# A change to a kernel

A Trainium2 kernel in Tile for eight cores. Each change is traced through the code before it is run; then its result is given, and at the end why.

## The inputs

From the reference program:

~~~python
kernel_name = 'mk_seq_preln_d1_jaxref_r4_2655cb'
~~~

The reference program's inputs, by name, type and shape, before any split over the cores:

~~~text
L0_attn_x: bfloat16 [8, 1024, 256]
L0_attn_W_dt: bfloat16 [256, 256]
L0_attn_b_dt: bfloat16 [256]
L0_attn_W_B: bfloat16 [8, 256]
L0_attn_W_C: bfloat16 [8, 256]
L0_attn_A_log: bfloat16 [256, 8]
L0_attn_D_param: bfloat16 [256]
L0_ffn_gate_w: bfloat16 [15, 256]
L0_ffn_fc1_w: bfloat16 [15, 512, 256]
L0_ffn_fc1_b: bfloat16 [15, 512]
L0_ffn_geglu_mult: bfloat16 [15, 256]
L0_ffn_fc2_w: bfloat16 [15, 256, 256]
L0_ffn_fc2_b: bfloat16 [15, 256]
L0_ffn_s_fc1_w: bfloat16 [1024, 256]
L0_ffn_s_fc1_b: bfloat16 [1024]
L0_ffn_s_geglu_mult: bfloat16 [512]
L0_ffn_s_fc2_w: bfloat16 [256, 512]
L0_ffn_s_fc2_b: bfloat16 [256]
~~~

## The kernel

This version passes the check below.

~~~python
import concourse.tile as tile
from concourse import mybir
from concourse import bass
from concourse.masks import make_identity, make_upper_triangular
from contextlib import ExitStack
AF = mybir.ActivationFunctionType
OP = mybir.AluOpType
F32 = mybir.dt.float32
BF = mybir.dt.bfloat16
AX = mybir.AxisListType
L, D, N, E, F, FS = 1024, 256, 8, 15, 256, 512
NT = L // 128
CH = [(0, 256), (256, 256), (512, 256), (768, 128), (896, 128)]
LD = [(0, 256), (256, 256), (512, 256), (768, 256)]
GRP = [0, 0, 1, 1]
CAP = [160, 128]
GTOK = [512, 384]
NCH = len(CH)
def input_shard_spec():
    return {"L0_attn_x": (("core_a", "core_b", "hbm"), None, None)}
def kernel(tc, ins, outs):
    nc = tc.nc
    out = outs[0]
    ins = {k: (v[:, :, :] if len(v.shape) == 3 else v[:, :] if len(v.shape) == 2 else v[:]) for k, v in ins.items()}
    x = ins["L0_attn_x"]
    with ExitStack() as es:
        cp = es.enter_context(tc.sbuf_pool(name="const", bufs=1))
        sm = es.enter_context(tc.sbuf_pool(name="small", bufs=4))
        rt = es.enter_context(tc.sbuf_pool(name="route", bufs=2))
        ps = es.enter_context(tc.psum_pool(name="psmm", bufs=4))
        pa = es.enter_context(tc.psum_pool(name="psacc", bufs=2))
        p2 = es.enter_context(tc.psum_pool(name="pssm", bufs=1))
        dr = es.enter_context(tc.tile_pool(name="dram", bufs=1, space=bass.MemoryType.DRAM))
        pl_ = es.enter_context(tc.psum_pool(name="pstl", bufs=1))
        wk = es.enter_context(tc.sbuf_pool(name="wk", bufs=2))
        nc.scalar.preload_act_table_set("softplus")
        xs = cp.tile([128, NT, D], BF, name="xs")
        for g in range(2):
            js = slice(g * 4, (g + 1) * 4)
            nc.sync.dma_start(out=xs[:, js], in_=x[0, g * 512:(g + 1) * 512].rearrange("(j p) d -> p j d", p=128))
        wbc = cp.tile([32, D], BF, name="wbc")
        wdt = cp.tile([128, 2, D], BF, name="wdt")
        ve = cp.tile([4, 128], BF, name="ve")
        alog = cp.tile([128, 2, N], BF, name="alog")
        nc.scalar.dma_start(out=wdt[:], in_=ins["L0_attn_W_dt"].rearrange("(h p) d -> p h d", p=128))
        nc.scalar.dma_start(out=wbc[0:8, :], in_=ins["L0_attn_W_B"])
        nc.scalar.dma_start(out=wbc[8:16, :], in_=ins["L0_attn_W_C"])
        nc.scalar.dma_start(out=wbc[16:31, :], in_=ins["L0_ffn_gate_w"])
        nc.scalar.dma_start(out=ve[0:2, :], in_=ins["L0_attn_b_dt"].rearrange("(h p) -> h p", p=128))
        nc.scalar.dma_start(out=ve[2:4, :], in_=ins["L0_attn_D_param"].rearrange("(h p) -> h p", p=128))
        nc.scalar.dma_start(out=alog[:], in_=ins["L0_attn_A_log"].rearrange("(h p) n -> p h n", p=128))
        ident = cp.tile([128, 128], BF, name="ident")
        make_identity(nc, ident[:])
        tri = cp.tile([128, 128], BF, name="tri")
        make_upper_triangular(nc, tri[:], val=1.0, diag=False)
        ones = cp.tile([128, 128], BF, name="ones")
        nc.gpsimd.memset(ones[:], 1.0)
        mhalf = cp.tile([128, NT], F32, name="mhalf")
        nc.gpsimd.memset(mhalf[:], -0.5)
        c_, r_ = (0.1 + 0.001) / 2, (0.1 - 0.001) / 2
        kt = 0.5 / (r_ + 1e-8)
        cb = cp.tile([128, 1], F32, name="cb")
        nc.gpsimd.memset(cb[:], -c_ * kt)
        ioE = cp.tile([128, E], F32, name="ioE")
        for e in range(E):
            nc.gpsimd.memset(ioE[:, e:e + 1], float(e))
        zt = cp.tile([128, 512], BF, name="zt")
        nc.gpsimd.memset(zt[:], 0.0)
        pwm = ps.tile([128, 512], F32, name="pwm", tag="mm")
        for i in range(14):
            nc.tensor.matmul(pwm[:], lhsT=zt[:, 0:128], rhs=zt[:], start=True, stop=True)
        mv = cp.tile([128, NT, 2], F32, name="mv")
        rstd = cp.tile([128, NT], F32, name="rstd")
        xln = rt.tile([128, NT, D], BF, name="xln", tag="xn", bufs=1)
        xlnT = cp.tile([128, 2, L], BF, name="xlnT")
        wdtT = cp.tile([128, 2, D], BF, name="wdtT")
        wbcT = cp.tile([128, 2, 32], BF, name="wbcT")
        bcT = cp.tile([16, L], BF, name="bcT")
        bcd = dr.tile([16, L], BF, name="bcd")
        dt = cp.tile([128, 2, L], F32, name="dt")
        vf = cp.tile([128, 4], F32, name="vf")
        pt = ps.tile([128, 4], BF, name="pv", tag="mm")
        nc.tensor.transpose(pt[:], ve[:], ident[0:4, 0:4])
        nc.vector.tensor_copy(vf[:], pt[:])
        pt = ps.tile([128, 2, D], BF, name="pt", tag="mm")
        for h in range(2):
            for g in range(2):
                nc.tensor.transpose(pt[:, h, g * 128:(g + 1) * 128], wdt[:, g, h * 128:(h + 1) * 128], ident[:])
        nc.scalar.copy(wdtT[:], pt[:])
        pt = ps.tile([128, 2, 32], BF, name="pt", tag="mm")
        for h in range(2):
            nc.tensor.transpose(pt[:, h, 0:31], wbc[0:31, h * 128:(h + 1) * 128], ident[0:31, 0:31])
        nc.scalar.copy(wbcT[:, :, 0:31], pt[:, :, 0:31])
        sp = None
        for g in range(2):
            js = slice(g * 4, (g + 1) * 4)
            sl = slice(g * 512, (g + 1) * 512)
            for j in range(g * 4, (g + 1) * 4):
                st = sm.tile([128, 6], F32, name="st")
                nc.vector.bn_stats(st[:], xs[:, j, :])
                nc.vector.bn_aggr(mv[:, j, :], st[:])
            nc.vector.tensor_scalar(out=rstd[:, js], in0=mv[:, js, 1], scalar1=1e-5, scalar2=None, op0=OP.add)
            nc.gpsimd.tensor_tensor(out=rstd[:, js], in0=rstd[:, js], in1=mhalf[:, js], op=OP.pow)
            for j in range(g * 4, (g + 1) * 4):
                nc.vector.tensor_scalar(out=xln[:, j, :], in0=xs[:, j, :], scalar1=mv[:, j, 0:1], scalar2=rstd[:, j:j + 1],
                                        op0=OP.subtract, op1=OP.mult)
            pt = ps.tile([128, 2, 512], BF, name="pt", tag="mm")
            for h in range(2):
                for jj in range(4):
                    nc.tensor.transpose(pt[:, h, jj * 128:(jj + 1) * 128], xln[:, g * 4 + jj, h * 128:(h + 1) * 128], ident[:])
            nc.vector.tensor_copy(xlnT[:, 0, sl], pt[:, 0])
            nc.scalar.copy(xlnT[:, 1, sl], pt[:, 1])
            pb = pa.tile([16, 512], F32, name="pb", tag="acc")
            for h in range(2):
                nc.tensor.matmul(pb[:], lhsT=wbcT[:, h, 0:16], rhs=xlnT[:, h, sl], start=h == 0, stop=h == 1)
            nc.vector.tensor_copy(bcT[:, sl], pb[:])
            nc.sync.dma_start(out=bcd[:, sl], in_=bcT[:, sl])
            for h in range(2):
                pz = ps.tile([128, 512], F32, name="pz", tag="mm")
                for k in range(2):
                    nc.tensor.matmul(pz[:], lhsT=wdtT[:, k, h * 128:(h + 1) * 128], rhs=xlnT[:, k, sl], start=k == 0, stop=k == 1)
                sp = nc.scalar.activation(out=dt[:, h, sl], in_=pz[:], func=AF.Softplus, bias=vf[:, h:h + 1])
        As = cp.tile([128, 2, N], F32, name="As")
        Ar = cp.tile([128, 2, N], F32, name="Ar")
        dtx = cp.tile([128, 2, L], BF, name="dtx")
        with tc.issue_after(sp.ins):
            nc.scalar.activation(out=As[:], in_=alog[:], func=AF.Tanh, scale=0.5 / (5.0 + 1e-8))
            nc.scalar.activation(out=As[:], in_=As[:], func=AF.Exp, scale=10.0)
            kA = -0.5 / (8.0 + 1e-8)
            nc.vector.tensor_scalar(out=Ar[:], in0=As[:], scalar1=kA, scalar2=None, op0=OP.mult)
            for g in range(2):
                sl = slice(g * 512, (g + 1) * 512)
                nc.scalar.activation(out=dt[:, :, sl], in_=dt[:, :, sl], func=AF.Tanh, scale=kt, bias=cb[:])
                nc.vector.tensor_scalar(out=dt[:, :, sl], in0=dt[:, :, sl], scalar1=r_ / 0.5, scalar2=c_, op0=OP.mult, op1=OP.add)
                nc.vector.tensor_tensor(out=dtx[:, :, sl], in0=dt[:, :, sl], in1=xlnT[:, :, sl], op=OP.mult)
        dgD = cp.tile([128, 2, 128], BF, name="dgD")
        for h in range(2):
            nc.gpsimd.tensor_scalar(out=dgD[:, h, :], in0=ident[:], scalar1=vf[:, 2 + h:3 + h], scalar2=None, op0=OP.mult)
        def load_bc(c):
            t0, TC = LD[c]
            sl = slice(t0, t0 + TC)
            BB = wk.tile([128, N, TC], BF, name="BB")
            CC = wk.tile([128, N, TC], BF, name="CC")
            nc.sync.dma_start(out=BB[:], in_=bcd[0:8, sl].partition_broadcast(128))
            i = nc.sync.dma_start(out=CC[:], in_=bcd[8:16, sl].partition_broadcast(128))
            return BB, CC, i
        bc = [load_bc(0), load_bc(1)]
        vl = cp.tile([102, 128], BF, name="vl")
        b2 = cp.tile([16, D], BF, name="b2")
        s1T = cp.tile([128, 2, 2 * FS], BF, name="s1T")
        s2T = cp.tile([128, 4, D], BF, name="s2T")
        w1T = cp.tile([128, E, 2, 2 * F], BF, name="w1T")
        w2T = cp.tile([128, E, 2, D], BF, name="w2T")
        xsds, ysds = [], []
        for g in range(2):
            xsds.append(dr.tile([E * CAP[g] + GTOK[g], D], BF, name=f"xsd{g}"))
            ysds.append(dr.tile([E * CAP[g] + GTOK[g], D], BF, name=f"ysd{g}"))
        def zero(g):
            rows = E * CAP[g] // 120 // 2
            return nc.sync.dma_start(out=xsds[g][0:E * CAP[g], :].rearrange("(p j r) d -> p j (r d)", p=120, r=2),
                                     in_=zt[0:120].unsqueeze(1).to_broadcast([120, rows, 512]))
        with tc.issue_after(bc[1][2].ins):
            nc.sync.dma_start(out=vl[0:60, :], in_=ins["L0_ffn_fc1_b"].rearrange("e (q p) -> (e q) p", p=128))
            nc.sync.dma_start(out=vl[60:90, :], in_=ins["L0_ffn_geglu_mult"].rearrange("e (q p) -> (e q) p", p=128))
            nc.sync.dma_start(out=vl[90:98, :], in_=ins["L0_ffn_s_fc1_b"].rearrange("(q p) -> q p", p=128))
            nc.sync.dma_start(out=vl[98:102, :], in_=ins["L0_ffn_s_geglu_mult"].rearrange("(q p) -> q p", p=128))
            nc.sync.dma_start(out=b2[0:15, :], in_=ins["L0_ffn_fc2_b"])
            nc.sync.dma_start(out=b2[15:16, :], in_=ins["L0_ffn_s_fc2_b"].rearrange("(a d) -> a d", a=1))
            zl = zero(0)
            nc.sync.dma_start_transpose(out=s1T[:], in_=ins["L0_ffn_s_fc1_w"])
            nc.sync.dma_start_transpose(out=s2T[:], in_=ins["L0_ffn_s_fc2_w"])
        def weights(e0, e1):
            for e in range(e0, e1):
                nc.sync.dma_start_transpose(out=w1T[:, e], in_=ins["L0_ffn_fc1_w"][e])
                i = nc.sync.dma_start_transpose(out=w2T[:, e], in_=ins["L0_ffn_fc2_w"][e])
            return i
        with tc.issue_after(zl.ins):
            wi = weights(0, 5)
        vlf = cp.tile([128, 102], F32, name="vlf")
        ptv = ps.tile([128, 102], BF, name="ptv", tag="mm")
        nc.tensor.transpose(ptv[:], vl[:], ident[0:102, 0:102])
        nc.vector.tensor_copy(vlf[:], ptv[:])
        x2 = cp.tile([128, NT, D], F32, name="x2")
        xn = rt.tile([128, NT, D], BF, name="xn", bufs=1)
        x2nT = cp.tile([128, 2, L], BF, name="x2nT")
        hprev = [None, None]
        mv2 = cp.tile([128, NT, 2], F32, name="mv2")
        rs2 = cp.tile([128, NT], F32, name="rs2")
        das, dbs, hhs, hcs, pys = {}, {}, {}, {}, {}
        def da(c, h):
            t0, TC = LD[c]
            sl = slice(t0, t0 + TC)
            d = wk.tile([128, N * TC], F32, name="da", bufs=4)
            v = d[:].rearrange("p (s n t) -> p s n t", s=2, n=N) if c == 3 else d[:].rearrange("p (s n t) -> p s n t", s=1, n=N)
            for n in range(N):
                nc.scalar.activation(out=v[:, :, n, :], in_=dt[:, h, sl].rearrange("p (s t) -> p s t", s=v.shape[1]), func=AF.Tanh, scale=Ar[:, h, n:n + 1])
            nc.scalar.activation(out=d[:], in_=d[:], func=AF.Exp, scale=8.0 / 0.5)
            das[c, h] = v
            if c == 3:
                das[4, h] = v[:, 1:2]
        def dbx(c, h):
            t0, TC = LD[c]
            sl = slice(t0, t0 + TC)
            d = wk.tile([128, N * TC], BF, name="db")
            if c == 3:
                v = d[:].rearrange("p (s n t) -> p s n t", s=2, n=N)
                for i in range(2):
                    nc.vector.tensor_tensor(out=v[:, i], in0=bc[c][0][:, :, i * 128:(i + 1) * 128],
                                            in1=dtx[:, h, t0 + i * 128:t0 + (i + 1) * 128].unsqueeze(1).to_broadcast([128, N, 128]), op=OP.mult)
                dbs[4, h] = v[:, 1:2]
            else:
                v = d[:].rearrange("p (s n t) -> p s n t", s=1, n=N)
                nc.vector.tensor_tensor(out=v[:, 0], in0=bc[c][0][:], in1=dtx[:, h, sl].unsqueeze(1).to_broadcast([128, N, TC]), op=OP.mult)
            dbs[c, h] = v
        def scan(c, h):
            TC = CH[c][1]
            a, b = das[c, h][:, 0], dbs[c, h][:, 0]
            if c > 0:
                t8 = sm.tile([128, N], F32, name="t8")
                nc.vector.tensor_tensor(out=t8[:], in0=a[:, :, 0], in1=hprev[h][:], op=OP.mult)
                nc.vector.tensor_tensor(out=b[:, :, 0], in0=b[:, :, 0], in1=t8[:], op=OP.add)
            nc.vector.memset(a[:, :, 0:1], 0.0)
            hh = wk.tile([128, N, TC], BF, name="hh", bufs=2)
            nc.vector.tensor_tensor_scan(out=hh[:].rearrange("p n t -> p (n t)"), data0=a.rearrange("p n t -> p (n t)"),
                                         data1=b.rearrange("p n t -> p (n t)"), initial=0.0, op0=OP.mult, op1=OP.add)
            if c < NCH - 1:
                hl = sm.tile([128, N], BF, name=f"hl{h}")
                nc.vector.tensor_copy(hl[:], hh[:, :, TC - 1])
                hprev[h] = hl
            hhs[c, h] = hh
        def hcm(c, h, eng):
            TC = CH[c][1]
            CC = bc[min(c, 3)][1]
            o = 128 if c == 4 else 0
            hc = wk.tile([128, N, TC], BF, name=f"hc{h}", bufs=1)
            eng.tensor_tensor(out=hc[:], in0=hhs[c, h][:], in1=CC[:, :, o:o + TC], op=OP.mult)
            hcs[c, h] = hc
        def ymm(c):
            t0, TC = CH[c]
            J, j0 = TC // 128, t0 // 128
            py = p2.tile([128, J, D], F32, name="py", tag="sm")
            for jj in range(J):
                j = j0 + jj
                for h in range(2):
                    o = py[:, jj, h * 128:(h + 1) * 128]
                    nc.tensor.matmul(o, lhsT=xlnT[:, h, j * 128:(j + 1) * 128], rhs=dgD[:, h, :], start=True, stop=False)
                    nc.tensor.matmul(o, lhsT=ident[:], rhs=xs[:, j, h * 128:(h + 1) * 128], start=False, stop=False)
                    for n in range(N):
                        nc.tensor.matmul(o, lhsT=hcs[c, h][:, n, jj * 128:(jj + 1) * 128], rhs=ident[:], start=False, stop=n == N - 1)
            nc.scalar.copy(x2[:, j0:j0 + J, :], py[:])
            pys[c] = py
        def bn(c):
            t0, TC = CH[c]
            J, j0 = TC // 128, t0 // 128
            for jj in range(J):
                st = sm.tile([128, 6], F32, name="st")
                nc.vector.bn_stats(st[:], pys[c][:, jj, :])
                nc.vector.bn_aggr(mv2[:, j0 + jj, :], st[:])
            js = slice(j0, j0 + J)
            nc.vector.tensor_scalar(out=rs2[:, js], in0=mv2[:, js, 1], scalar1=1e-5, scalar2=None, op0=OP.add)
            nc.gpsimd.tensor_tensor(out=rs2[:, js], in0=rs2[:, js], in1=mhalf[:, js], op=OP.pow)
        plrs = {}
        def norm(c):
            t0, TC = CH[c]
            J, j0 = TC // 128, t0 // 128
            for jj in range(J):
                j = j0 + jj
                nc.vector.tensor_scalar(out=xn[:, j, :], in0=pys[c][:, jj, :], scalar1=mv2[:, j, 0:1], scalar2=rs2[:, j:j + 1], op0=OP.subtract, op1=OP.mult)
            pt = ps.tile([128, 2, TC], BF, name="pt", tag="mm")
            for jj in range(J):
                for h in range(2):
                    nc.tensor.transpose(pt[:, h, jj * 128:(jj + 1) * 128], xn[:, j0 + jj, h * 128:(h + 1) * 128], ident[:])
            nc.scalar.copy(x2nT[:, :, t0:t0 + TC], pt[:])
            plr = p2.tile([128, 2, J, 16], F32, name="plr", tag="sm")
            plrs[c] = plr
            for jj in range(J):
                j = j0 + jj
                for h in range(2):
                    nc.tensor.matmul(plr[:, 0, jj, 0:E], lhsT=x2nT[:, h, j * 128:(j + 1) * 128], rhs=wbcT[:, h, 16:31], start=h == 0, stop=h == 1)
        mkb = cp.tile([128, NT, E], BF, name="mkb")
        RT = {}
        def route1(c):
            t0, TC = CH[c]
            J, j0 = TC // 128, t0 // 128
            dense = c == NCH - 1
            plr = plrs[c]
            lg = rt.tile([128, J, E], F32, name="lg")
            nc.vector.tensor_copy(lg[:], plr[:, 0, :, 0:E])
            m8 = rt.tile([128, J, 8], F32, name="m8")
            ix = rt.tile([128, J, 8], mybir.dt.uint32, name="ix")
            for jj in range(J):
                nc.vector.max(m8[:, jj, :], lg[:, jj, :])
                nc.vector.max_index(ix[:, jj, :], m8[:, jj, :], lg[:, jj, :])
            ixf = rt.tile([128, J, 3], F32, name="ixf")
            nc.vector.tensor_copy(ixf[:], ix[:, :, 0:3])
            M = rt.tile([128, J, 3, E], F32, name="M")
            sh4 = [128, J, 3, E]
            nc.vector.tensor_tensor(out=M[:], in0=ioE[:].unsqueeze(1).unsqueeze(1).to_broadcast(sh4),
                                    in1=ixf[:].unsqueeze(3).to_broadcast(sh4), op=OP.is_equal)
            mk = rt.tile([128, J, E], F32, name="mk")
            nc.vector.tensor_reduce(out=mk[:], in_=M[:].rearrange("p j k e -> p j e k"), axis=AX.X, op=OP.add)
            RT[c] = dict(lg=lg, m8=m8, M=M, mk=mk)
            if not dense:
                first = CH[GRP.index(GRP[c])][0] // 128
                nc.vector.tensor_copy(mkb[:, j0:j0 + J, :], mk[:])
                for jj in range(J):
                    j = j0 + jj
                    for i in range(first, j):
                        nc.tensor.matmul(plr[:, 1, jj, 0:E], lhsT=ones[:], rhs=mkb[:, i, :], start=i == first, stop=False)
                    nc.tensor.matmul(plr[:, 1, jj, 0:E], lhsT=tri[:], rhs=mkb[:, j, :], start=j == first, stop=True)
        def route2(c):
            t0, TC = CH[c]
            J, j0 = TC // 128, t0 // 128
            g = GRP[c]
            sh4 = [128, J, 3, E]
            sh3 = [128, J, E]
            rk = rt.tile([128, J, E], F32, name="rk")
            nc.vector.scalar_tensor_tensor(out=rk[:], in0=ioE[:].unsqueeze(1).to_broadcast(sh3), scalar=float(CAP[g]), in1=plrs[c][:, 1, :, 0:E], op0=OP.mult, op1=OP.add)
            t4 = rt.tile([128, J, 3, E], F32, name="t4")
            nc.vector.tensor_tensor(out=t4[:], in0=RT[c]["M"][:], in1=rk[:].unsqueeze(2).to_broadcast(sh4), op=OP.mult)
            posf = rt.tile([128, J, 3], F32, name="posf")
            nc.vector.tensor_reduce(out=posf[:], in_=t4[:], axis=AX.X, op=OP.add)
            posu = rt.tile([128, J * 3], mybir.dt.uint32, name="posu", bufs=4)
            nc.vector.tensor_copy(posu[:], posf[:].rearrange("p j k -> p (j k)"))
            RT[c]["posu"] = posu
        def scatter(c):
            t0, TC = CH[c]
            J, j0 = TC // 128, t0 // 128
            g = GRP[c]
            for jj in range(J):
                for k in range(3):
                    i = jj * 3 + k
                    sc = nc.gpsimd.indirect_dma_start(out=xsds[g][:, :], out_offset=bass.IndirectOffsetOnAxis(ap=RT[c]["posu"][:, i:i + 1], axis=0),
                                                      in_=xn[:, j0 + jj, :], in_offset=None).ins
                    tc.declare_no_dep(sc, group=f"sc{g}", reason="the scatters write distinct rows")
                    tc.add_to_no_dep_group(f"sc{g}", sc)
        def route3(c):
            t0, TC = CH[c]
            J, j0 = TC // 128, t0 // 128
            dense = c == NCH - 1
            lg, m8, M, mk = (RT[c][k] for k in ("lg", "m8", "M", "mk"))
            sh4 = [128, J, 3, E]
            sh3 = [128, J, E]
            df = rt.tile([128, J, E], F32, name="df")
            nc.vector.tensor_tensor(out=df[:], in0=lg[:], in1=m8[:, :, 0:1].to_broadcast(sh3), op=OP.subtract)
            ex = rt.tile([128, J, E], F32, name="ex")
            th = rt.tile([128, J, E], F32, name="th")
            nc.scalar.activation(out=th[:], in_=df[:], func=AF.Tanh, scale=0.5)
            dn = rt.tile([128, J, E], F32, name="dn")
            nc.vector.tensor_scalar(out=dn[:], in0=th[:], scalar1=-1.0, scalar2=1.0, op0=OP.mult, op1=OP.add)
            nc.vector.reciprocal(dn[:], dn[:])
            nc.vector.scalar_tensor_tensor(out=ex[:], in0=th[:], scalar=1.0, in1=dn[:], op0=OP.add, op1=OP.mult)
            z = rt.tile([128, J], F32, name="z")
            nc.vector.tensor_reduce(out=z[:], in_=ex[:], axis=AX.X, op=OP.add)
            nc.vector.tensor_tensor(out=ex[:], in0=ex[:], in1=mk[:], op=OP.mult)
            s3 = rt.tile([128, J], F32, name="s3")
            nc.vector.tensor_reduce(out=s3[:], in_=ex[:], axis=AX.X, op=OP.add)
            nc.vector.scalar_tensor_tensor(out=s3[:], in0=z[:], scalar=1e-20, in1=s3[:], op0=OP.mult, op1=OP.add)
            nc.vector.reciprocal(s3[:], s3[:])
            comb = rt.tile([128, J, 16], BF, name="comb")
            nc.vector.memset(comb[:, :, 15:16], 1.0)
            nc.vector.tensor_tensor(out=ex[:], in0=ex[:], in1=s3[:].unsqueeze(2).to_broadcast(sh3), op=OP.mult)
            nc.vector.tensor_copy(comb[:, :, 0:E], ex[:])
            w = ex
            if not dense:
                t5 = rt.tile([128, J, 3, E], F32, name="t5")
                nc.vector.tensor_tensor(out=t5[:], in0=M[:], in1=ex[:].unsqueeze(2).to_broadcast(sh4), op=OP.mult)
                w = rt.tile([128, J, 3], F32, name="w", bufs=4)
                nc.vector.tensor_reduce(out=w[:], in_=t5[:], axis=AX.X, op=OP.add)
            ptc = ps.tile([16, TC], BF, name="ptc", tag="mm")
            for jj in range(J):
                nc.tensor.transpose(ptc[:, jj * 128:(jj + 1) * 128], comb[:, jj, :], ident[:])
            cbT = rt.tile([16, TC], BF, name="cbT", bufs=4)
            nc.vector.tensor_copy(cbT[:], ptc[:])
            RT[c].update(w=w, cbT=cbT)
        def fold(e, eng):
            for q in range(2):
                m = vlf[:, 60 + 2 * e + q:61 + 2 * e + q]
                if eng is nc.scalar:
                    nc.scalar.activation(out=w2T[:, e, q, :], in_=w2T[:, e, q, :], func=AF.Copy, scale=m)
                else:
                    eng.tensor_scalar(out=w2T[:, e, q, :], in0=w2T[:, e, q, :], scalar1=m, scalar2=None, op0=OP.mult)
        def fold_s():
            for q in range(4):
                nc.vector.tensor_scalar(out=s2T[:, q, :], in0=s2T[:, q, :], scalar1=vlf[:, 98 + q:99 + q], scalar2=None, op0=OP.mult)
        def gate(a, ge, px, b, dve, xb):
            if dve:
                nc.vector.scalar_tensor_tensor(out=a, in0=px, scalar=b, in1=ge, op0=OP.add, op1=OP.mult)
            else:
                nc.scalar.activation(out=xb, in_=px, func=AF.Identity, bias=b)
        def shared(c, R, dve=True):
            t0, TC = CH[c]
            J, j0 = TC // 128, t0 // 128
            sl = slice(t0, t0 + TC)
            a = wk.tile([128, 4, TC], BF, name="as")
            for q2 in range(2):
                pg = ps.tile([128, 2, TC], F32, name="pg", tag="mm")
                px = ps.tile([128, 2, TC], F32, name="px", tag="mm")
                for i in range(2):
                    q = q2 * 2 + i
                    for k in range(2):
                        nc.tensor.matmul(pg[:, i, :], lhsT=s1T[:, k, FS + q * 128:FS + (q + 1) * 128], rhs=x2nT[:, k, sl], start=k == 0, stop=k == 1)
                for i in range(2):
                    q = q2 * 2 + i
                    for k in range(2):
                        nc.tensor.matmul(px[:, i, :], lhsT=s1T[:, k, q * 128:(q + 1) * 128], rhs=x2nT[:, k, sl], start=k == 0, stop=k == 1)
                ge = wk.tile([128, 2, TC], BF, name="ge")
                xb = wk.tile([128, 2, TC], BF, name="xb") if not dve else ge
                for i in range(2):
                    q = q2 * 2 + i
                    nc.scalar.activation(out=ge[:, i, :], in_=pg[:, i, :], func=AF.Gelu, bias=vlf[:, 94 + q:95 + q])
                    gate(a[:, q, :], ge[:, i, :], px[:, i, :], vlf[:, 90 + q:91 + q], dve, xb[:, i, :])
                if not dve:
                    nc.gpsimd.tensor_tensor(out=a[:, q2 * 2:q2 * 2 + 2, :], in0=ge[:], in1=xb[:], op=OP.mult)
            pc = pa.tile([128, J, D], F32, name="pc", tag="acc")
            for jj in range(J):
                nc.tensor.matmul(pc[:, jj, :], lhsT=R["cbT"][:, jj * 128:(jj + 1) * 128], rhs=b2[:], start=True, stop=False)
                for q in range(4):
                    nc.tensor.matmul(pc[:, jj, :], lhsT=a[:, q, jj * 128:(jj + 1) * 128], rhs=s2T[:, q, :], start=False, stop=q == 3)
            js = slice(j0, j0 + J)
            nc.vector.tensor_tensor(out=x2[:, js, :], in0=pc[:], in1=x2[:, js, :], op=OP.add)
        NE = [3, 5]
        def xload(g):
            ne = NE[g]
            for e0 in range(0, E, ne):
                xT = wk.tile([128, 2, ne * CAP[g]], BF, name=f"xT{g}", tag="xT", bufs=2)
                nc.sync.dma_start_transpose(out=xT[:], in_=xsds[g][e0 * CAP[g]:(e0 + ne) * CAP[g], :])
                yield xT
        def experts(g, xts):
            C = CAP[g]
            ne = NE[g]
            tail = C - 128
            for e0 in range(0, E, ne):
                xT = next(xts)
                ysb = wk.tile([128, ne, D], BF, name="ysb")
                if tail:
                    pt2 = pl_.tile([128, D], F32, name="pt2", tag="tl")
                for e in range(e0, e0 + ne):
                    o = (e - e0) * C
                    pg = ps.tile([128, 2, C], F32, name="pg", tag="mm")
                    px = ps.tile([128, 2, C], F32, name="px", tag="mm")
                    for q in range(2):
                        for k in range(2):
                            nc.tensor.matmul(pg[:, q, :], lhsT=w1T[:, e, k, F + q * 128:F + (q + 1) * 128], rhs=xT[:, k, o:o + C], start=k == 0, stop=k == 1)
                    for q in range(2):
                        for k in range(2):
                            nc.tensor.matmul(px[:, q, :], lhsT=w1T[:, e, k, q * 128:(q + 1) * 128], rhs=xT[:, k, o:o + C], start=k == 0, stop=k == 1)
                    ge = wk.tile([128, 2, C], BF, name="gee")
                    xb = wk.tile([128, 2, C], BF, name="xbe") if g == 0 else ge
                    a = wk.tile([128, 2, C], BF, name="ae")
                    for q in range(2):
                        nc.scalar.activation(out=ge[:, q, :], in_=pg[:, q, :], func=AF.Gelu, bias=vlf[:, 4 * e + 2 + q:4 * e + 3 + q])
                        gate(a[:, q, :], ge[:, q, :], px[:, q, :], vlf[:, 4 * e + q:4 * e + q + 1], g == 1, xb[:, q, :])
                    if g == 0:
                        nc.gpsimd.tensor_tensor(out=a[:], in0=ge[:], in1=xb[:], op=OP.mult)
                    py = pa.tile([128, D], F32, name="pyy", tag="acc")
                    for q in range(2):
                        nc.tensor.matmul(py[:], lhsT=a[:, q, 0:128], rhs=w2T[:, e, q, :], start=q == 0, stop=q == 1)
                    nc.scalar.copy(ysb[:, e - e0, :], py[:])
                    if tail:
                        i3 = e - e0
                        for q in range(2):
                            nc.tensor.matmul(pt2[i3 * 32:(i3 + 1) * 32, :], lhsT=a[:, q, 128:C], rhs=w2T[:, e, q, :], start=q == 0, stop=q == 1,
                                             tile_position=(0, i3 * 32))
                    if e < e0 + ne - 1:
                        yield
                nc.sync.dma_start(out=ysds[g][e0 * C:(e0 + ne) * C, :].rearrange("(e c) d -> c e d", c=C)[0:128], in_=ysb[:])
                if tail:
                    yst = wk.tile([96, D], BF, name="yst")
                    nc.vector.tensor_copy(yst[:], pt2[0:96, :])
                    for i in range(ne):
                        nc.sync.dma_start(out=ysds[g][(e0 + i) * C + 128:(e0 + i + 1) * C, :], in_=yst[i * 32:(i + 1) * 32, :])
                yield
        def dense_last(R):
            t0, TC = CH[NCH - 1]
            j = t0 // 128
            for e in range(E):
                pe = ps.tile([128, 4, 128], F32, name="pe", tag="mm")
                for q in (2, 3, 0, 1):
                    for k in range(2):
                        nc.tensor.matmul(pe[:, q, :], lhsT=w1T[:, e, k, q * 128:(q + 1) * 128], rhs=x2nT[:, k, t0:t0 + 128], start=k == 0, stop=k == 1)
                ge = wk.tile([128, 2, 128], BF, name="ged", bufs=2)
                a = wk.tile([128, 2, 128], BF, name="ad", bufs=2)
                for q in range(2):
                    nc.scalar.activation(out=ge[:, q, :], in_=pe[:, 2 + q, :], func=AF.Gelu, bias=vlf[:, 4 * e + 2 + q:4 * e + 3 + q])
                    nc.vector.scalar_tensor_tensor(out=a[:, q, :], in0=pe[:, q, :], scalar=vlf[:, 4 * e + q:4 * e + q + 1], in1=ge[:, q, :], op0=OP.add, op1=OP.mult)
                py = pa.tile([128, D], F32, name="pyd", tag="acc")
                for q in range(2):
                    nc.tensor.matmul(py[:], lhsT=a[:, q, :], rhs=w2T[:, e, q, :], start=q == 0, stop=q == 1)
                if e == E - 1:
                    fin = wk.tile([128, 1, D], BF, name="find")
                    o = fin[:, 0, :]
                else:
                    o = x2[:, j, :]
                nc.vector.scalar_tensor_tensor(out=o, in0=py[:], scalar=R["w"][:, 0, e:e + 1], in1=x2[:, j, :], op0=OP.mult, op1=OP.add)
            return fin
        def combine(c, R):
            g = GRP[c]
            t0, TC = CH[c]
            J, j0 = TC // 128, t0 // 128
            fin = wk.tile([128, J, D], BF, name="fin", bufs=4)
            for jj in range(J):
                j = j0 + jj
                for k in range(3):
                    gt = wk.tile([128, D], BF, name="gt", bufs=4)
                    ii = jj * 3 + k
                    nc.gpsimd.indirect_dma_start(out=gt[:], out_offset=None, in_=ysds[g][:, :],
                                                 in_offset=bass.IndirectOffsetOnAxis(ap=R["posu"][:, ii:ii + 1], axis=0))
                    o = fin[:, jj, :] if k == 2 else x2[:, j, :]
                    nc.vector.scalar_tensor_tensor(out=o, in0=gt[:], scalar=R["w"][:, jj, k:k + 1], in1=x2[:, j, :], op0=OP.mult, op1=OP.add)
            return fin
        def send(c, fin):
            t0, TC = CH[c]
            J = TC // 128
            every = wk.tile([128, 8, J, D], BF, name="every", tag="da", bufs=4)
            with tc.collective(replica_groups=[list(range(8))], shared_outs=[every[:]], sems=1) as cc:
                (recv,) = cc.sems
                inc = cc.remote_dma_broadcast_einops(every[:], fin[:], remote_sem=recv, repeat="R p j f -> S p R j f")
                cc.wait_inc(recv, inc, acquire=[every[:]])
            for i in range(2):
                if J == 2:
                    sel, rr, tt = every[:, :, i, :], slice(0, 8), t0 + i * 128
                else:
                    sel, rr, tt = every[:, i * 4:(i + 1) * 4, 0, :], slice(i * 4, (i + 1) * 4), t0
                (nc.sync, nc.scalar)[i].dma_start(out=out[rr, tt:tt + 128, :].rearrange("r p d -> p r d"), in_=sel)
        V, P, A = nc.vector, nc.gpsimd, nc.scalar
        ET = mybir.EngineType
        with tc.manual_schedule(engines={ET.DVE, ET.Activation, ET.Pool}):
            da(0, 0); dbx(0, 0); dbx(0, 1); da(0, 1)
            with tc.issue_after(wi.ins):
                bc.append(load_bc(2))
            with tc.issue_after(bc[2][2].ins):
                wi = weights(5, 11)
            scan(0, 0); hcm(0, 0, P); da(1, 0)
            scan(0, 1); hcm(0, 1, P); dbx(1, 0); da(1, 1)
            ymm(0)
            scan(1, 0)
            bn(0); hcm(1, 0, P); dbx(1, 1); da(2, 0)
            norm(0); fold_s()
            scan(1, 1); da(2, 1)
            fold(0, P)
            with tc.issue_after(wi.ins):
                bc.append(load_bc(3))
            with tc.issue_after(bc[3][2].ins):
                wi = weights(11, E)
            with tc.issue_after(wi.ins):
                zero(1)
            route1(0); hcm(1, 1, V); route2(0); ymm(1); dbx(2, 0); bn(1); scatter(0); dbx(2, 1)
            norm(1); route3(0); route1(1); route2(1); scatter(1)
            da(3, 0); scan(2, 0); hcm(2, 0, P); fold(1, P); fold(2, P); da(3, 1); route3(1)
            xts = xload(0)
            EA = experts(0, xts)
            shared(0, RT[0], False)
            scan(2, 1); hcm(2, 1, V); dbx(3, 0); dbx(3, 1); fold(3, A); fold(4, A); fold(5, A)
            shared(1, RT[1], False)
            next(EA); fold(6, A); ymm(2)
            scan(3, 0); next(EA); fold(7, A)
            hcm(3, 0, V); bn(2); next(EA); fold(8, A)
            norm(2); scan(3, 1); next(EA); fold(9, A); hcm(3, 1, V)
            route1(2); next(EA); fold(10, A); route2(2); ymm(3); scatter(2)
            scan(4, 0); next(EA); fold(11, A); bn(3)
            hcm(4, 0, V); norm(3); next(EA); fold(12, A)
            scan(4, 1); next(EA); fold(13, A); hcm(4, 1, V)
            route1(3); route2(3); ymm(4); scatter(3); next(EA); fold(14, A)
            bn(4); route3(2); norm(4); next(EA); route3(3); route1(4); route3(4)
            for _ in EA:
                pass
            xts = xload(1)
            shared(2, RT[2]); shared(3, RT[3])
            EB = experts(1, xts)
            for _ in EB:
                pass
            shared(4, RT[4])
            fins = [combine(c, RT[c]) for c in range(2)]
            find = dense_last(RT[4])
            fins += [combine(c, RT[c]) for c in range(2, 4)]
        for c in range(4):
            send(c, fins[c])
        send(4, find)
~~~

## The check

Each version is built for the chip and then run in the instruction-level simulator with its race detector on. The run must end, and the outputs must be finite and agree with the reference within bounds. A version can fail by a data race, a semaphore race, a deadlock, NaN or inf, wrong values, a read of memory that it has not written, or a refusal by the build. The simulator fills memory that was never written with NaN and refuses most reads of bytes that still belong to an earlier tile. Tile gives a tile its slot at its first write; tiles of one tag take their slots in the order in which the code first writes them, while other ready work may be reordered; a deadlock over slots is found when the kernel is built. The race detector takes semaphore waits and drains, with what follows from them, as order. Queue order serves between TensorE's matmuls and transposes, except in the row-tile case below; on another engine it does not order a compute instruction's write after an earlier compute instruction's read, whatever the distance. It also counts as data races, when nothing orders them, two engines on one PSUM bank and 32-partition quadrant, reads included; two matmuls from different row tiles of one tiling mode into one bank and quadrant; and two Pool instructions in which different Q7 cores both read or both write the same 16 partitions, the cores being counted from each operand's start partition. A wait on an engine's compute instruction covers its earlier compute instructions. Most reads of SBUF or PSUM bytes last written under another tensor's name are refused, padding included.

## Change 1, to the kernel above

~~~diff
--- before.py
+++ after.py
@@ -363,7 +363,7 @@
             nc.vector.tensor_copy(comb[:, :, 0:E], ex[:])
             w = ex
             if not dense:
-                t5 = rt.tile([128, J, 3, E], F32, name="t5")
+                t5 = rt.tile([128, J, 3, E], F32, name="t5", tag="t4")
                 nc.vector.tensor_tensor(out=t5[:], in0=M[:], in1=ex[:].unsqueeze(2).to_broadcast(sh4), op=OP.mult)
                 w = rt.tile([128, J, 3], F32, name="w", bufs=4)
                 nc.vector.tensor_reduce(out=w[:], in_=t5[:], axis=AX.X, op=OP.add)
@@ -388,11 +388,12 @@
                 nc.vector.scalar_tensor_tensor(out=a, in0=px, scalar=b, in1=ge, op0=OP.add, op1=OP.mult)
             else:
                 nc.scalar.activation(out=xb, in_=px, func=AF.Identity, bias=b)
-        def shared(c, R, dve=True):
-            t0, TC = CH[c]
-            J, j0 = TC // 128, t0 // 128
+        sha = {}
+        def shared1(c, dve):
+            t0, TC = CH[c]
             sl = slice(t0, t0 + TC)
             a = wk.tile([128, 4, TC], BF, name="as")
+            sha[c] = a
             for q2 in range(2):
                 pg = ps.tile([128, 2, TC], F32, name="pg", tag="mm")
                 px = ps.tile([128, 2, TC], F32, name="px", tag="mm")
@@ -412,6 +413,10 @@
                     gate(a[:, q, :], ge[:, i, :], px[:, i, :], vlf[:, 90 + q:91 + q], dve, xb[:, i, :])
                 if not dve:
                     nc.gpsimd.tensor_tensor(out=a[:, q2 * 2:q2 * 2 + 2, :], in0=ge[:], in1=xb[:], op=OP.mult)
+        def shared2(c, R):
+            t0, TC = CH[c]
+            J, j0 = TC // 128, t0 // 128
+            a = sha[c]
             pc = pa.tile([128, J, D], F32, name="pc", tag="acc")
             for jj in range(J):
                 nc.tensor.matmul(pc[:, jj, :], lhsT=R["cbT"][:, jj * 128:(jj + 1) * 128], rhs=b2[:], start=True, stop=False)
@@ -430,11 +435,30 @@
             C = CAP[g]
             ne = NE[g]
             tail = C - 128
+            st = {}
+            def second(e):
+                a, ysb, pt2 = st.pop(e)
+                i3 = e % ne
+                e0 = e - i3
+                py = pa.tile([128, D], F32, name="pyy", tag="acc")
+                for q in range(2):
+                    nc.tensor.matmul(py[:], lhsT=a[:, q, 0:128], rhs=w2T[:, e, q, :], start=q == 0, stop=q == 1)
+                nc.scalar.copy(ysb[:, i3, :], py[:])
+                if tail:
+                    for q in range(2):
+                        nc.tensor.matmul(pt2[i3 * 32:(i3 + 1) * 32, :], lhsT=a[:, q, 128:C], rhs=w2T[:, e, q, :], start=q == 0, stop=q == 1,
+                                         tile_position=(0, i3 * 32))
+                if i3 == ne - 1:
+                    nc.sync.dma_start(out=ysds[g][e0 * C:(e0 + ne) * C, :].rearrange("(e c) d -> c e d", c=C)[0:128], in_=ysb[:])
+                    if tail:
+                        yst = wk.tile([96, D], BF, name="yst")
+                        nc.vector.tensor_copy(yst[:], pt2[0:96, :])
+                        for i in range(ne):
+                            nc.sync.dma_start(out=ysds[g][(e0 + i) * C + 128:(e0 + i + 1) * C, :], in_=yst[i * 32:(i + 1) * 32, :])
             for e0 in range(0, E, ne):
                 xT = next(xts)
                 ysb = wk.tile([128, ne, D], BF, name="ysb")
-                if tail:
-                    pt2 = pl_.tile([128, D], F32, name="pt2", tag="tl")
+                pt2 = pl_.tile([128, D], F32, name="pt2", tag="tl") if tail else None
                 for e in range(e0, e0 + ne):
                     o = (e - e0) * C
                     pg = ps.tile([128, 2, C], F32, name="pg", tag="mm")
@@ -447,33 +471,30 @@
                             nc.tensor.matmul(px[:, q, :], lhsT=w1T[:, e, k, q * 128:(q + 1) * 128], rhs=xT[:, k, o:o + C], start=k == 0, stop=k == 1)
                     ge = wk.tile([128, 2, C], BF, name="gee")
                     xb = wk.tile([128, 2, C], BF, name="xbe") if g == 0 else ge
-                    a = wk.tile([128, 2, C], BF, name="ae")
+                    a = wk.tile([128, 2, C], BF, name="ae", bufs=2)
                     for q in range(2):
                         nc.scalar.activation(out=ge[:, q, :], in_=pg[:, q, :], func=AF.Gelu, bias=vlf[:, 4 * e + 2 + q:4 * e + 3 + q])
+                    for q in range(2):
                         gate(a[:, q, :], ge[:, q, :], px[:, q, :], vlf[:, 4 * e + q:4 * e + q + 1], g == 1, xb[:, q, :])
                     if g == 0:
                         nc.gpsimd.tensor_tensor(out=a[:], in0=ge[:], in1=xb[:], op=OP.mult)
-                    py = pa.tile([128, D], F32, name="pyy", tag="acc")
-                    for q in range(2):
-                        nc.tensor.matmul(py[:], lhsT=a[:, q, 0:128], rhs=w2T[:, e, q, :], start=q == 0, stop=q == 1)
-                    nc.scalar.copy(ysb[:, e - e0, :], py[:])
-                    if tail:
-                        i3 = e - e0
-                        for q in range(2):
-                            nc.tensor.matmul(pt2[i3 * 32:(i3 + 1) * 32, :], lhsT=a[:, q, 128:C], rhs=w2T[:, e, q, :], start=q == 0, stop=q == 1,
-                                             tile_position=(0, i3 * 32))
-                    if e < e0 + ne - 1:
-                        yield
-                nc.sync.dma_start(out=ysds[g][e0 * C:(e0 + ne) * C, :].rearrange("(e c) d -> c e d", c=C)[0:128], in_=ysb[:])
-                if tail:
-                    yst = wk.tile([96, D], BF, name="yst")
-                    nc.vector.tensor_copy(yst[:], pt2[0:96, :])
-                    for i in range(ne):
-                        nc.sync.dma_start(out=ysds[g][(e0 + i) * C + 128:(e0 + i + 1) * C, :], in_=yst[i * 32:(i + 1) * 32, :])
-                yield
+                    st[e] = (a, ysb, pt2)
+                    if e >= 1:
+                        second(e - 1)
+                    yield
+            second(E - 1)
         def dense_last(R):
             t0, TC = CH[NCH - 1]
             j = t0 // 128
+            st = {}
+            fin = wk.tile([128, 1, D], BF, name="find")
+            def second(e):
+                a = st.pop(e)
+                py = pa.tile([128, D], F32, name="pyd", tag="acc")
+                for q in range(2):
+                    nc.tensor.matmul(py[:], lhsT=a[:, q, :], rhs=w2T[:, e, q, :], start=q == 0, stop=q == 1)
+                o = fin[:, 0, :] if e == E - 1 else x2[:, j, :]
+                nc.vector.scalar_tensor_tensor(out=o, in0=py[:], scalar=R["w"][:, 0, e:e + 1], in1=x2[:, j, :], op0=OP.mult, op1=OP.add)
             for e in range(E):
                 pe = ps.tile([128, 4, 128], F32, name="pe", tag="mm")
                 for q in (2, 3, 0, 1):
@@ -484,16 +505,12 @@
                 for q in range(2):
                     nc.scalar.activation(out=ge[:, q, :], in_=pe[:, 2 + q, :], func=AF.Gelu, bias=vlf[:, 4 * e + 2 + q:4 * e + 3 + q])
                     nc.vector.scalar_tensor_tensor(out=a[:, q, :], in0=pe[:, q, :], scalar=vlf[:, 4 * e + q:4 * e + q + 1], in1=ge[:, q, :], op0=OP.add, op1=OP.mult)
-                py = pa.tile([128, D], F32, name="pyd", tag="acc")
-                for q in range(2):
-                    nc.tensor.matmul(py[:], lhsT=a[:, q, :], rhs=w2T[:, e, q, :], start=q == 0, stop=q == 1)
-                if e == E - 1:
-                    fin = wk.tile([128, 1, D], BF, name="find")
-                    o = fin[:, 0, :]
-                else:
-                    o = x2[:, j, :]
-                nc.vector.scalar_tensor_tensor(out=o, in0=py[:], scalar=R["w"][:, 0, e:e + 1], in1=x2[:, j, :], op0=OP.mult, op1=OP.add)
-            return fin
+                st[e] = a
+                if e >= 1:
+                    second(e - 1)
+                yield
+            second(E - 1)
+            yield fin
         def combine(c, R):
             g = GRP[c]
             t0, TC = CH[c]
@@ -525,7 +542,7 @@
                 (nc.sync, nc.scalar)[i].dma_start(out=out[rr, tt:tt + 128, :].rearrange("r p d -> p r d"), in_=sel)
         V, P, A = nc.vector, nc.gpsimd, nc.scalar
         ET = mybir.EngineType
-        with tc.manual_schedule(engines={ET.DVE, ET.Activation, ET.Pool}):
+        with tc.manual_schedule(engines={ET.DVE, ET.Activation, ET.Pool, ET.PE}):
             da(0, 0); dbx(0, 0); dbx(0, 1); da(0, 1)
             with tc.issue_after(wi.ins):
                 bc.append(load_bc(2))
@@ -533,46 +550,50 @@
                 wi = weights(5, 11)
             scan(0, 0); hcm(0, 0, P); da(1, 0)
             scan(0, 1); hcm(0, 1, P); dbx(1, 0); da(1, 1)
-            ymm(0)
-            scan(1, 0)
-            bn(0); hcm(1, 0, P); dbx(1, 1); da(2, 0)
+            scan(1, 0); dbx(1, 1); da(2, 0)
+            ymm(0); bn(0); hcm(1, 0, P)
+            scan(1, 1); da(2, 1)
             norm(0); fold_s()
-            scan(1, 1); da(2, 1)
-            fold(0, P)
             with tc.issue_after(wi.ins):
                 bc.append(load_bc(3))
             with tc.issue_after(bc[3][2].ins):
                 wi = weights(11, E)
             with tc.issue_after(wi.ins):
                 zero(1)
-            route1(0); hcm(1, 1, V); route2(0); ymm(1); dbx(2, 0); bn(1); scatter(0); dbx(2, 1)
-            norm(1); route3(0); route1(1); route2(1); scatter(1)
-            da(3, 0); scan(2, 0); hcm(2, 0, P); fold(1, P); fold(2, P); da(3, 1); route3(1)
+            hcm(1, 1, V); route1(0); dbx(2, 0); route2(0); ymm(1); bn(1); scatter(0); dbx(2, 1)
+            norm(1); route3(0); route1(1); da(3, 0); route2(1); scatter(1)
+            scan(2, 0); hcm(2, 0, P); da(3, 1); fold(0, A); fold(1, A); fold(2, A); route3(1)
             xts = xload(0)
             EA = experts(0, xts)
-            shared(0, RT[0], False)
+            shared1(0, False)
             scan(2, 1); hcm(2, 1, V); dbx(3, 0); dbx(3, 1); fold(3, A); fold(4, A); fold(5, A)
-            shared(1, RT[1], False)
-            next(EA); fold(6, A); ymm(2)
-            scan(3, 0); next(EA); fold(7, A)
-            hcm(3, 0, V); bn(2); next(EA); fold(8, A)
-            norm(2); scan(3, 1); next(EA); fold(9, A); hcm(3, 1, V)
-            route1(2); next(EA); fold(10, A); route2(2); ymm(3); scatter(2)
-            scan(4, 0); next(EA); fold(11, A); bn(3)
-            hcm(4, 0, V); norm(3); next(EA); fold(12, A)
-            scan(4, 1); next(EA); fold(13, A); hcm(4, 1, V)
-            route1(3); route2(3); ymm(4); scatter(3); next(EA); fold(14, A)
+            shared1(1, False)
+            next(EA); ymm(2); next(EA); fold(6, A)
+            scan(3, 0); hcm(3, 0, V); bn(2); next(EA); fold(7, A); next(EA)
+            norm(2); scan(3, 1); hcm(3, 1, V); next(EA); fold(8, A); fold(9, A)
+            route1(2); route2(2); ymm(3); scatter(2)
+            next(EA); fold(10, A); next(EA)
+            scan(4, 0); bn(3); hcm(4, 0, V); norm(3); next(EA); fold(11, A); next(EA)
+            scan(4, 1); hcm(4, 1, V); next(EA); fold(12, A); next(EA)
+            route1(3); route2(3); ymm(4); scatter(3); fold(13, A); fold(14, A)
             bn(4); route3(2); norm(4); next(EA); route3(3); route1(4); route3(4)
             for _ in EA:
                 pass
+            shared2(0, RT[0]); shared2(1, RT[1])
             xts = xload(1)
-            shared(2, RT[2]); shared(3, RT[3])
+            shared1(2, True); shared1(3, True)
             EB = experts(1, xts)
+            next(EB); next(EB)
+            shared2(2, RT[2]); shared2(3, RT[3])
             for _ in EB:
                 pass
-            shared(4, RT[4])
+            shared1(4, True)
             fins = [combine(c, RT[c]) for c in range(2)]
-            find = dense_last(RT[4])
+            DL = dense_last(RT[4])
+            next(DL)
+            shared2(4, RT[4])
+            for find in DL:
+                pass
             fins += [combine(c, RT[c]) for c in range(2, 4)]
         for c in range(4):
             send(c, fins[c])
~~~

### Trace

1. The hunks, in order.
- `t5` takes tag `t4` in `rt` (bufs=2).
- `shared` is split into `shared1(c, dve)`, which keeps its tile `as` in `sha[c]`, and `shared2(c, R)`, which reads `R["cbT"]`, `b2`, `s2T` and writes `pc` and `x2`.
- `experts` moves its second matmul into `second(e)`, run one expert late; `pt2` (tag `tl`), `ysb` and `a` travel in `st`. There is now one yield per expert.
- `ae` gets an explicit bufs=2, and the gates follow both Gelus.
- `dense_last` becomes a generator with the same delay; `find` is created first.
- The manual schedule now includes `ET.PE`.
- The body is reordered: `ymm(0)` later, folds moved to ACT, `shared2(0)` and `shared2(1)` after EA is drained.

2. `t5` on tag `t4`. Both have shape [128, J, 3, E] in F32, at most 2*3*15*4 = 360 bytes per partition. Writers and readers (`tensor_tensor`, `tensor_reduce`) are all on DVE, in code order: t4(0), t5(0), t4(1), t5(1), and so on. Is any old tile still needed when its slot is taken? Each is reduced right after it is written, so no. Closed.

3. Split scan order at the start. `hc0` and `hc1` have bufs=1. `hcm(1, 0, P)` stands after `ymm(0)`, and `hcm(1, 1, V)` after it too, so each rewrite waits on an earlier PE read. `hh` has two slots: scan(1,0) needs hcm(0,0), and scan(1,1) needs hcm(0,1); both are earlier in the code. scan(2,0) needs hcm(1,0), and scan(2,1) needs hcm(1,1), also earlier. `da` has four: da(2,0) takes da(0,0)'s slot after scan(0,0), and da(3,0) takes da(1,0)'s after scan(1,0). Closed.

4. Tag `sm` (bufs=1) under PE order. The first writes run py(0), plr(0), py(1), plr(1), py(2), plr(2), py(3), plr(3), py(4), plr(4). plr(0) is written after the DVE normalisation read py(0); py(1) comes after `route2(0)`, the last reader of plr(0). Trips 2 and 3 have the same form: `route2(2); ymm(3)` and `route2(3); ymm(4)`. No later instruction holds an earlier slot. Closed.

5. `as` in `wk` (bufs=2). shared1(0) and shared1(1) fill both slots. shared1(2) stands after shared2(0), shared1(3) after shared2(1), and shared1(4) after shared2(2). Closed by code order.

6. `ae` with bufs=2. Expert e writes its `a`, then `second(e-1)` reads the previous one. Expert e+1 takes the slot of e-1, whose reads precede it. In the middle, at e=7, the slot of e=5 was read by `second(5)` during e=6. Closed for that tag.

7. Lifetime of `cbT`. The line is `cbT = rt.tile([16, TC], BF, name="cbT", bufs=4)`, written by `nc.vector.tensor_copy(cbT[:], ptc[:])`. `route3` runs for c = 0, 1, 2, 3, 4, so there are five tiles over four slots. The fifth write, in `route3(4)`, needs cbT(0) released. Its only reader is the matmul with `lhsT=R["cbT"]` in `shared2(0, RT[0])`. In the earlier code `shared(0, ...)` was long before `route3(4)`; now shared2(0) stands after `for _ in EA: pass`, which follows `route3(4)`. Can shared2(0) nevertheless run while DVE is held at that copy?

8. Position of EA at `route3(4)`. The `next(EA)` calls before it are 2 around ymm(2), 2 after scan(3,0), 1 after norm(2), 2 after ymm(3), 2 after scan(4,0), 2 after scan(4,1) and 1 after norm(4): 12. Experts 0 to 11 have issued their first half, and `second` has run through e=10. Experts 12, 13 and 14 remain for the drain loop, all ahead of shared2(0) on PE.

9. The drain loop on PE, which now keeps code order.
- Resuming for e=12, the group e0=12 makes a new `pt2`; the first-half matmuls of expert 12 run, then `second(11)`.
- `second(11)`: i3 = 11 % 3 = 2, so it finishes the group 9 to 11 and issues `nc.vector.tensor_copy(yst[:], pt2[0:96, :])` on DVE.
- Resuming for e=13, `second(12)` writes the new `pt2` at partitions 0 to 31 (C = 160, tail = 32). The pool is `pl_` with bufs=1, so this first write needs the old `pt2` released, and its reader is the `yst` copy of `second(11)`.

10. DVE order. ET.DVE is in the manual schedule, and the `yst` copy of `second(11)` is coded after `route3(4)`. The `cbT` copy of `route3(4)` stands in front of it on the same engine. Under the manual order nothing coded behind a waiting instruction on this engine overtakes it.

11. The cycle.
- DVE: the copy into cbT(4) waits for the release of cbT(0).
- That release waits for the shared2(0) matmul on PE.
- PE reaches it only after `second(12)` writes the new `pt2`.
- That write waits for the `yst` copy of group 9 to 11.
- The `yst` copy sits behind the cbT(4) copy on DVE.
Could a slot other than cbT(0)'s come free? cbT(1) is read only by shared2(1), cbT(2) by shared2(2) and cbT(3) by shared2(3), all later still. No slot of the four can be free. The cycle stands on every schedule that honours the two manual orders.

12. Remaining places. `posu` and `w` (bufs=4) have four users each, since `route3(4)` makes no `w`. `dense_last` yields `fin` last, so `find` ends as the tile. In `dense_last`, `ad` has two slots with the same one-expert delay as step 6. The folds for experts 0 to 2 on ACT precede EA's use. None fails sooner.

13. Weighing. The one fault found is a closed wait ring through tags `cbT` and `tl`, certain once PE and DVE both keep code order. Slot deadlocks are found when the kernel is built, so it should be met before any values are computed. The forecast is a deadlock.

Verdict before the run: it deadlocks (chance of passing: 4 in 100).

### Result

The version deadlocked.

~~~text
concourse.bass_interp.DeadlockException: Deadlock detected!
Tile xT1_1869 (needed by I-1870, InstDmaTransposeAnt from kernel.py::432) is waiting for a slot of tag 'xT' of pool 'wk' (bufs=2); all of that tag's slots are held by xT0_1571, xT1_1751.
Tile cbT_1569 (needed by I-1570, InstTensorCopy from kernel.py::374) is waiting for a slot of tag 'cbT' (without tag= or offset=, a tile's tag is its name) of pool 'route' (bufs=4); all of that tag's slots are held by cbT_1473, cbT_1533, cbT_691, cbT_804.
Tile pt2_1574 (needed by I-1627, InstMatmult from kernel.py::449) is waiting for a slot of tag 'tl' of pool 'pstl' (bufs=1); all of that tag's slots are held by pt2_1325.
If the tiles on a line above must be live at the same time, raise bufs= for their tag or give some of them another tag.
Core 0, ins I-1601, InstTensorCopy from kernel.py::455 deadlocked waiting for instruction I-1570, InstTensorCopy from kernel.py::374 to start in instruction I-1601
Core 0, ins I-1602, InstDMACopy from kernel.py::457 deadlocked waiting for instruction I-1601, InstTensorCopy from kernel.py::455 to complete in instruction I-1602
Core 0, ins I-1603, InstDMACopy from kernel.py::457 deadlocked waiting for instruction I-1601, InstTensorCopy from kernel.py::455 to complete in instruction I-1603
Core 0, ins I-1628, InstMatmult from kernel.py::449 deadlocked waiting for instruction I-1627, InstMatmult from kernel.py::449 to start in instruction I-1628
Core 0, ins I-1631, InstMatmult from kernel.py::468 deadlocked waiting for instruction I-1628, InstMatmult from kernel.py::449 to start in instruction I-1631
Core 0, ins I-1632, InstMatmult from kernel.py::468 deadlocked waiting for instruction I-1631, InstMatmult from kernel.py::468 to start in instruction I-1632
Core 0, ins I-1633, InstMatmult from kernel.py::468 deadlocked waiting for instruction I-1632, InstMatmult from kernel.py::468 to start in instruction I-1633
[cut]
~~~

## Trying a fix

Steps 7 to 11 found it: cbT_1569 is the fifth cbT, I-1601 the yst copy behind I-1570, and pt2_1574 the group 12 tile; xT1_1869 follows from that stall. Five cbT must be live, so bufs=5 supplies the slot and keeps the delayed shared2 calls.

~~~diff
--- before.py
+++ after.py
@@ -371,5 +371,5 @@
             for jj in range(J):
                 nc.tensor.transpose(ptc[:, jj * 128:(jj + 1) * 128], comb[:, jj, :], ident[:])
-            cbT = rt.tile([16, TC], BF, name="cbT", bufs=4)
+            cbT = rt.tile([16, TC], BF, name="cbT", bufs=5)
             nc.vector.tensor_copy(cbT[:], ptc[:])
             RT[c].update(w=w, cbT=cbT)
~~~

With five slots the copy in route3(4) waits for no release, so DVE reaches the yst copy, pt2 comes free and PE reaches shared2(0). The slot costs 512 bytes per partition, while moving t5 to tag t4 freed at least 720, so space should hold. The tags as, ae, hc, hh, da, sm and acc release in code order. A race or another deadlock hidden by the first remains possible, but none shows. Chance of passing: 88 in 100.

The patched version passed the check.

The run confirms the forecast: with `bufs=5` the build completes and no fault appears behind the deadlock (the patched version was not run on a chip). It cures the fault by giving each of the five chunks its own slot; it adds no order and takes back no part of the change. It costs 512 bytes per partition, since every slot of a tag has the size of its largest tile. The pass does not measure the space left, and the code shows no other place to mend.

## Why change 1 failed

A tile's slot comes free only after its last use, and a write that waits for a slot holds everything coded behind it on an engine in manual order. That a tile takes its slot at its first write comes from the slot statement under "The check", and that a waiting write holds everything coded behind it comes from the manual schedule. Before the change, `shared(0, RT[0], False)` and `shared(1, RT[1], False)` stood before `route3(4)`, and PE was outside the manual schedule.

On a chip. The build stops while the instructions are being ordered, so no program exists and nothing reaches a chip.

The trace in hindsight. The forecast of a deadlock was right, and by the reported cause. Steps 7 to 11 decided it; the `next(EA)` calls before `route3(4)`, recounted in groups of 2, 2, 1, 2, 2, 2 and 1, are twelve. The patched version passed with only the `cbT` count raised.

Step 2 is false in "t4(0), t5(0), t4(1), t5(1), and so on": `route2(2)` and `route2(3)` both precede `route3(2)` and `route3(3)`, so the later order is t4(2), t4(3), t5(2), t5(3). Each is still reduced right after its write, so the step's close stands.

To carry over. When a consumer is moved later past other producers of its tag, and an engine joins a manual order, count the tiles of that tag written before the consumer against `bufs`, and follow what the blocked write holds up on its engine.
